# A change to a kernel

A Trainium2 kernel in Tile. Each change is traced through the code before it is run; then its result is given, and at the end why.

## The inputs

From the reference program:

~~~python
kernel_name = 'mk_gps_d1_gnn_r16_01db31'
~~~

The reference program's inputs, by name, type and shape:

~~~text
x: float32 [3125, 256]
src: int32 [53125]
dst: int32 [53125]
edge_weight: float32 [53125]
L0_gnn_W: float32 [256, 256]
L0_gnn_b: float32 [256]
L0_mix_Wq: float32 [256, 256]
L0_mix_Wk: float32 [256, 256]
L0_mix_Wv: float32 [256, 256]
L0_mix_Wm: float32 [256, 256]
L0_mix_W1: float32 [512, 512]
L0_mix_W2: float32 [512, 256]
L0_mix_g1: float32 [256]
L0_mix_b1: float32 [256]
L0_mix_g2: float32 [256]
L0_mix_b2: float32 [256]
L0_ffn_gate_w: float32 [256, 16]
L0_ffn_gate_b: float32 [16]
L0_ffn_w1: float32 [16, 256, 512]
L0_ffn_w2: float32 [16, 256, 512]
L0_ffn_w3: float32 [16, 512, 256]
~~~

## The kernel

This version passes the check below. Parts that the changes do not touch are left out, as marked.

~~~python
from contextlib import ExitStack, nullcontext
import concourse.bass as bass
import concourse.tile as tile
from concourse import mybir
from concourse._compat import with_exitstack
from concourse.masks import make_identity
F32 = mybir.dt.float32
BF16 = mybir.dt.bfloat16
I32 = mybir.dt.int32
AF = mybir.ActivationFunctionType
ALU = mybir.AluOpType
AX = mybir.AxisListType
PSUM = bass.MemoryType.PSUM
DRAM = bass.MemoryType.DRAM
N = 3125
C = 256
E = 53125
P = 128
V = 125
NT = N // V
H = 8
D = C // H
NE = 16
F = 512
LANES = 128
NU = (2 * N + NE * (LANES - 1)) // LANES
PAIRS = NU // 2
NL = 2 * PAIRS + NE
PAIR_STEPS = (0, 20, PAIRS)
ODD_STEPS = (0, 5, 9, NE)
EARLY = 6
EARLY_TILES = 15
XW = C + 2
EJ = E // V
GN = 5
NG = N // GN
GC = NG // V
WIN = 128
PARTS = ((0, 4), (4, 8), (8, 16), (16, NT))
RND = 12582912.0
ATT_EPS = 1e-6
# ... lines 42 to 49 stand in the diff
def tile_gps_layer(ctx: ExitStack, tc: tile.TileContext, a: dict, out: bass.AP):
    nc = tc.nc
    const = ctx.enter_context(tc.tile_pool(name="const", bufs=1))
    small = ctx.enter_context(tc.tile_pool(name="small", bufs=4))
    dram = ctx.enter_context(tc.tile_pool(name="dram", bufs=1, space=DRAM))
    xn_d = dram.tile([N, XW], F32, name="xn_d")
    y_d = dram.tile([NT * P, C], F32, name="y_d")
    first_d = dram.tile([NG, 1], I32, name="first_d")
    adj_d = [dram.tile([P, 25, t1 - t0, P], F32, name=f"adj_d{i}") for i, (t0, t1) in enumerate(PARTS)]
    def row_bcast(src, n, name, pool=const):
        t = pool.tile([P, n], F32, name=name)
        nc.gpsimd.dma_start(t, bass.AP(tensor=src.tensor, offset=src.offset, ap=[[0, P], [1, n]]))
        return t
    def rsqrt(var, n):
        v = small.tile([P, 13], F32, name="rs_v")[:, :n]
        hv = small.tile([P, 13], F32, name="rs_h")[:, :n]
        bits = small.tile([P, 13], I32, name="rs_b")[:, :n]
# ... lines 67 to 70 left out
        nc.vector.tensor_scalar(bits, v.bitcast(I32), 1, None, op0=ALU.logical_shift_right)
        nc.vector.tensor_scalar(y.bitcast(I32), bits, -1.0, float(0x5F3759DF), op0=ALU.mult, op1=ALU.add)
        for _ in range(3):
# ... lines 74 to 81 left out
    def rounded(to, src, by, shift):
        nc.vector.tensor_scalar(to, src, 1.0 / by, -shift / by, op0=ALU.mult, op1=ALU.add)
        nc.vector.tensor_scalar(to, to, RND, RND, op0=ALU.add, op1=ALU.subtract)
    def placed(node, pool, shape, name):
        hi = pool.tile(shape, F32, name=f"{name}_a")
        rounded(hi, node, 125.0, 62.0)
        r = pool.tile(shape, F32, name=f"{name}_r")
        nc.vector.scalar_tensor_tensor(r, hi, -125.0, node, op0=ALU.mult, op1=ALU.add)
        t = pool.tile(shape, F32, name=f"{name}_t")
        rounded(t, r, 5.0, 2.0)
        nc.vector.scalar_tensor_tensor(r, t, -5.0, r, op0=ALU.mult, op1=ALU.add)
        row = pool.tile(shape, F32, name=f"{name}_p")
        nc.vector.scalar_tensor_tensor(row, r, 25.0, hi, op0=ALU.mult, op1=ALU.add)
        return t, r, row
    ident = const.tile([128, 128], F32, name="ident")
    make_identity(nc, ident)
    x_all = const.tile([P, NT, C], F32, name="x_all")
    iota_p = const.tile([128, P], F32, name="iota_p")
    nc.gpsimd.iota(iota_p, pattern=[[1, P]], base=0, channel_multiplier=0, allow_small_or_imprecise_dtypes=True)
    ones = const.tile([P, P], F32, name="ones")
    nc.gpsimd.memset(ones, 1.0)
    before = const.tile([V, V], F32, name="before")
    nc.gpsimd.affine_select(out=before, in_=ones[:V, :V], pattern=[[1, V]], compare_op=ALU.is_gt, fill=0.0,
                            base=0, channel_multiplier=-1)
    half_w = ExitStack()
    w_mix = half_w.enter_context(tc.tile_pool(name="w_mix", bufs=1, side="right"))
    work = half_w.enter_context(tc.tile_pool(name="work", bufs=3, side="right"))
    keys = w_mix.tile([128, 25, 13, 2, 2], BF16, name="keys")
    wgts = w_mix.tile([128, 25, 13, 3, 2], BF16, name="wgts")
    iota_2 = const.tile([128, P, 2], BF16, name="iota_2")
    nc.gpsimd.tensor_copy(iota_2, iota_p[:, :, None].to_broadcast([128, P, 2]))
    loops = const.tile([1, 1], I32, name="loops")
    logits = const.tile([P, NT, NE], F32, name="logits")
    mv_g = const.tile([P, NT, 2], F32, name="mv_g")
    n_more = const.tile([1, 3], I32, name="n_more")
    first = ExitStack()
    w_first = first.enter_context(tc.tile_pool(name="w_first", bufs=1))
# ... lines 119 to 140 stand in the diff
        if t == 19:
            nc.sync.dma_start(out[N:, :].rearrange("(p r) (k c) -> p (r k) c", r=2, k=2),
                              ones[:, None, :].to_broadcast([LANES, 4, P]))
    g1 = const.tile([128, 2], F32, name="g1")
    nc.gpsimd.dma_start(g1, a["g1"])
    b1 = const.tile([128, 2], F32, name="b1")
    nc.gpsimd.dma_start(b1, a["b1"])
    g2 = row_bcast(a["g2"], C, "g2", w_mix)
    gate_b = row_bcast(a["gate_b"], NE, "gate_b")
    gate_w = const.tile([128, 2, NE], F32, name="gate_w")
    nc.gpsimd.dma_start(gate_w, a["gate_w"].rearrange("(k p) e -> p k e", p=128))
    cb = w_mix.tile([P, C], F32, name="cb")
    nc.gpsimd.tensor_tensor(cb, b2, gnn_b, op=ALU.add)
    xnT = w_mix.tile([128, 2, NT * P], F32, name="xnT")
# ... lines 155 to 161 stand in the diff
    def bank_a(of=4 * P):
        return adj_ps.tile([128, 512], F32, name="pa")[:, :of].rearrange("p (i e) -> p i e", e=of // 4)
    kv = ExitStack()
    kv_ps = kv.enter_context(tc.tile_pool(name="kv_ps", bufs=1, space=PSUM))
    prep_pool = ExitStack()
    prep = prep_pool.enter_context(tc.tile_pool(name="prep", bufs=1))
    def windows():
        thr = prep.tile([V, GC], F32, name="thr")
        nc.gpsimd.iota(thr, pattern=[[GN * V, GC]], base=0, channel_multiplier=GN,
                       allow_small_or_imprecise_dtypes=True)
        heads = prep.tile([V, V], F32, name="heads")
        d0 = prep.tile([V, 1], F32, name="d0")
        nc.vector.tensor_copy(d0, dst_0)
        ins = nc.vector.tensor_scalar(heads, ident[:V, :V], d0, None, op0=ALU.mult)
        def busy(n):
            pd = bank_a()
            for i in range(n):
                nc.tensor.matmul(pd[:, i % 4, :], lhsT=ones, rhs=ones, start=True, stop=True)
# ... lines 180 to 186 stand in the diff
        shape = [V, GC, V]
        nc.vector.tensor_tensor(cmp_h, ph[:, None, :].to_broadcast(shape), thr[:, :, None].to_broadcast(shape),
                                op=ALU.is_lt)
        nc.vector.tensor_reduce(row_f, cmp_h, AX.X, ALU.add)
        nc.vector.tensor_scalar(row_f, row_f, -1.0, 0.0, op0=ALU.add, op1=ALU.max)
        row_i = prep.tile([V, GC], I32, name="row_i")
        nc.vector.tensor_copy(row_i, row_f)
        rows = prep.tile([V, GC, EJ], I32, name="rows")
        dst_v = a["dst"].rearrange("(p j) -> p j", p=V)
        for i in range(GC):
            nc.gpsimd.indirect_dma_start(out=rows[:, i, :], out_offset=None, in_=dst_v,
                                         in_offset=bass.IndirectOffsetOnAxis(ap=row_i[:, i : i + 1], axis=0))
        yield
        start_f = prep.tile([V, GC], F32, name="start_f")
        start_i = prep.tile([V, GC], I32, name="start_i")
        win = prep.tile([V, GC, WIN, 3], I32, name="win")
        for i in range(GC):
            at = slice(i, i + 1)
            cmp_r = prep.tile([V, EJ], BF16, name="cmp_r", bufs=2)
            nc.vector.tensor_tensor(cmp_r, rows[:, i, :], thr[:, at].to_broadcast([V, EJ]), op=ALU.is_lt)
            nc.vector.tensor_reduce(start_f[:, at], cmp_r, AX.X, ALU.add)
            nc.vector.scalar_tensor_tensor(start_f[:, at], row_f[:, at], float(EJ), start_f[:, at], op0=ALU.mult,
                                           op1=ALU.add)
            nc.vector.tensor_scalar(start_f[:, at], start_f[:, at], float(E - WIN), None, op0=ALU.min)
            nc.vector.tensor_copy(start_i[:, at], start_f[:, at])
            nc.gpsimd.indirect_dma_start(out=win[:, i, :, :].rearrange("p e w -> p (e w)"), out_offset=None,
                                         in_=a["edges"][:, :],
                                         in_offset=bass.IndirectOffsetOnAxis(ap=start_i[:, at], axis=0))
            if i < GC - 1:
                yield
        nc.sync.dma_start(first_d.rearrange("(i r) o -> r (i o)", r=V), start_i)
        yield
        shape = [V, GC, WIN]
        src_f = prep.tile(shape, F32, name="src_f")
        nc.vector.tensor_copy(src_f, win[:, :, :, 0])
        tile_s, _, row_s = placed(src_f, prep, shape, "src")
        yield
        dd = prep.tile(shape, F32, name="dd")
        nc.vector.tensor_tensor(dd, win[:, :, :, 1], thr[:, :, None].to_broadcast(shape), op=ALU.subtract)
        ok = prep.tile(shape, F32, name="ok")
        nc.vector.tensor_scalar(ok, dd, 0.0, None, op0=ALU.is_ge)
        nc.vector.scalar_tensor_tensor(ok, dd, float(GN - 1), ok, op0=ALU.is_le, op1=ALU.mult)
        key = prep.tile(shape, F32, name="key")
        nc.vector.scalar_tensor_tensor(key, tile_s, float(GN), dd, op0=ALU.mult, op1=ALU.add)
# ... lines 231 to 236 left out
        yield
        turned = prep.tile([128, 3, 25, 26], F32, name="turned")
        nc.gpsimd.memset(turned[:, :, :, 25:], 0.0)
        for h, of in enumerate((key, row_s, wgt)):
            for i0, n in ((0, 4), (4, 1)):
                pk = bank_a().rearrange("p i e -> p (i e)")
                for i in range(n):
                    nc.tensor.transpose(pk[:, i * V : (i + 1) * V], of[:, i0 + i, :], ident[:V, :V])
                nc.scalar.copy(turned[:, h, 5 * i0 : 5 * (i0 + n), :25],
# ... lines 246 to 249 left out
        for i in range(3):
            part = wgts.rearrange("p a b h j -> p (a b) h j")[:, :, i, :]
            nc.gpsimd.tensor_copy(part, pairs[:, 2])
            if i < 2:
                nc.gpsimd.tensor_tensor(pairs[:, 2], pairs[:, 2], part, op=ALU.subtract)
# ... lines 255 to 257 left out
        nc.vector.tensor_scalar(missed, pt, float(E), float(EJ), op0=ALU.is_lt, op1=ALU.mult)
        nc.vector.tensor_copy(loops, missed)
    def adjacency(part, ai, t, n, to):
        one = hot.tile([128, 2, 2, P, 2], BF16, name="one", bufs=4)
        wone = hot.tile([128, 2, 3, P, 2], BF16, name="wone")
        if t + 1 < NT:
            ql, w = keys[:, ai, t // 2 : t // 2 + 2], wgts[:, ai, t // 2 : t // 2 + 2]
            shape = [128, 4, P, 2]
            nc.vector.tensor_tensor(one.rearrange("p b h e j -> p (b h) e j"),
                                    iota_2[:, None, :, :].to_broadcast(shape),
                                    ql.rearrange("p b h j -> p (b h) j")[:, :, None, :].to_broadcast(shape),
                                    op=ALU.is_equal)
            shape = [128, 2, 3, P, 2]
            nc.vector.tensor_tensor(wone, one[:, :, 1:2, :, :].to_broadcast(shape),
                                    w[:, :, :, None, :].to_broadcast(shape), op=ALU.mult)
        else:
            for j in range(min(n, 2)):
                ql, w = keys[:, ai + j : ai + n : 2, t // 2, :, 0], wgts[:, ai + j : ai + n : 2, t // 2, :, 0]
                b = ql.shape[1]
                shape = [128, b, 2, P]
                nc.vector.tensor_tensor(one[:, :b, :, :, j], iota_p[:, None, None, :].to_broadcast(shape),
                                        ql[:, :, :, None].to_broadcast(shape), op=ALU.is_equal)
                shape = [128, b, 3, P]
                nc.vector.tensor_tensor(wone[:, :b, :, :, j], one[:, :b, 1:2, :, j].to_broadcast(shape),
                                        w[:, :, :, None].to_broadcast(shape), op=ALU.mult)
        pa = bank_a()
        for j in range(n):
            for i in range(3):
# ... lines 286 to 293 stand in the diff
            for t in range(t0, t1 - 3, 4):
                todo.append((part, ai, t, 4,
                             lambda d, ai=ai, t=t - t0: d[:, ai, t : t + 4, :]))
        if (t1 - t0) % 4:
            for ai in range(0, 25, 4):
                n = min(4, 25 - ai)
                todo.append((part, ai, t1 - 1, n,
# ... lines 301 to 307 stand in the diff
    less = w_mix.tile([P, NT], F32, name="less")
    v_ring = [w_mix.tile([P, 2, 129], F32, name=f"v_sb{i}") for i in range(3)]
    for v_sb in v_ring:
        nc.vector.memset(v_sb[:, :, 128:129], 1.0)
    ready = {}
    def deviations(t0, t1):
        ready[t0] = rsqrt(mv[:, t0:t1, 1], t1 - t0)
        nc.vector.tensor_scalar(by[:, t0:t1], ready[t0], 1.0, None, op0=ALU.add)
        nc.vector.scalar_tensor_tensor(less[:, t0:t1], mv[:, t0:t1, 0], -1.0, ready[t0], op0=ALU.mult, op1=ALU.mult)
    def moments(t0, t1):
        for i in range(t0, t1):
            stats(mv[:, i, :], x_all[:, i, :])
        for batch in BATCHES:
            if batch[1] == t1:
                deviations(*batch)
    pieces = windows()
    with tc.issue_after(next(pieces).ins):
        moments(*BATCHES[0])
    def normed(t):
        nonlocal rstd, r0
        for t0, t1 in BATCHES:
            if t == t0:
                rstd, r0 = ready.pop(t0), t0
        xn = work.tile([P, C], F32, name="xn", bufs=4)
        ins = nc.vector.tensor_scalar(xn, x_all[:, t, :], mv[:, t, 0:1], rstd[:, t - r0 : t - r0 + 1],
                                      op0=ALU.subtract, op1=ALU.mult)
        with tc.issue_after(ins.ins):
            for _ in range(LISTS.get(t, 0)):
                next(pieces, None)
            if t in AHEAD:
                moments(*AHEAD[t])
        ptr = a_ps.tile([128, 2, P], F32, name="tok", bufs=3)
        for k in range(2):
            nc.tensor.transpose(ptr[:, k, :], xn[:, k * 128 : (k + 1) * 128], ident)
        nc.scalar.copy(xnT[:, :, t * P : (t + 1) * P], ptr)
    def projected(t):
        cols = slice(t * P, (t + 1) * P)
        pyk = a_ps.tile([P, 2 * C], F32, name="big")
        pv = a_ps.tile([P, C], F32, name="tok", bufs=3)
        for k in range(2):
            nc.tensor.matmul(pyk, lhsT=xnT[:, k, cols], rhs=wcat[:, k, : 2 * C], start=(k == 0), stop=(k == 1))
        for k in range(2):
            last = nc.tensor.matmul(pv, lhsT=xnT[:, k, cols], rhs=wcat[:, k, 2 * C :], start=(k == 0), stop=(k == 1))
        ek = work.tile([P, C], F32, name="ek", bufs=2)
        nc.scalar.activation(ek, pyk[:, C:], AF.Exp)
        k_sb = work.tile([P, C], F32, name="k_sb")
        nc.scalar.activation(k_sb, pyk[:, C:], AF.Relu)
        nc.vector.scalar_tensor_tensor(k_sb, ek, 1.0, k_sb, op0=ALU.min, op1=ALU.add)
        v_sb = v_ring[t % 3]
        v_copy = nc.scalar.activation(v_sb[:, :, :128], pv.rearrange("p (c v) -> p c v", c=2), AF.Copy, scale=1.0 / N)
        nc.scalar.copy(y_all[:, t, :], pyk[:, :C])
        stored = nc.sync.dma_start(y_d[t * P : (t + 1) * P, :], y_all[:, t, :])
        with tc.issue_after(stored.ins):
            load_later(t)
        with tc.issue_after(v_copy.ins):
            nc.scalar.activation(x_all[:, t, :], x_all[:, t, :], AF.Identity, scale=by[:, t : t + 1],
                                 bias=less[:, t : t + 1])
        return last, k_sb, v_sb
    def summed(t, k_sb, v_sb):
# ... lines 367 to 372 stand in the diff
    for t in range(NT):
        if t == HOT:
            for _ in pieces:
                pass
            prep_pool.close()
# ... lines 378 to 456 stand in the diff
        rows = nbr.tile([P, NT - PARTS[-1][0], P], F32, name="nbr")[:, : t1 - t0, :]
        flat = adj_d[part].rearrange("q a t l -> (q a t l)")[t * size : t * size + P * (t1 - t0) * P]
        nc.sync.dma_start(rows, flat.rearrange("(p t l) -> p t l", p=P, l=P))
        return rows
    def messages(part, t, n, alone=False):
        t0, t1 = PARTS[part]
        if alone:
            pb = bank_a(2 * C)[:P].rearrange("p (a b) c -> p a (b c)", a=2)
        else:
            pb = b_ps.tile([P, 2, C], F32, name="pb")
        for i in range(n):
            rows = neighbours(part, t + i)
            for k in range(t0, t1):
                nc.tensor.matmul(pb[:, i, :], lhsT=rows[:, k - t0, :], rhs=y_all[:, k, :],
# ... lines 471 to 498 stand in the diff
            cols = slice(i * P, (i + 1) * P)
            pw = a_ps.tile([P, C], F32, name="tok", bufs=3)
            for k in range(2):
                nc.tensor.matmul(pw, lhsT=qT[:, k, cols], rhs=kvw[:, k, :], start=(k == 0), stop=(k == 1))
            stats(mv[:, i, :], pw)
            nc.scalar.copy(mw[:, i, :], pw)
            yield
        rstd = rsqrt(mv[:, :nt, 1], nt)
        mT = mix.tile([128, 2, GROUP * P], F32, name="mT", bufs=1)
        for i in range(nt):
            nc.vector.tensor_scalar(mw[:, i, :], mw[:, i, :], mv[:, i, 0:1], rstd[:, i : i + 1],
                                    op0=ALU.subtract, op1=ALU.mult)
            ptr = a_ps.tile([128, 2, P], F32, name="tok", bufs=3)
            for k in range(2):
                nc.tensor.transpose(ptr[:, k, :], mw[:, i, k * 128 : (k + 1) * 128], ident)
            for k in range(2):
                nc.scalar.activation(mT[:, k, i * P : (i + 1) * P], ptr[:, k, :], AF.Identity,
                                     bias=b1[:, k : k + 1], scale=g1[:, k : k + 1])
            yield
        hT = mix.tile([128, 4, GROUP * P], F32, name="hT", bufs=1)
        for j in range(4):
            ph = a_ps.tile([128, 512], F32, name="big")
            for k in range(4):
                rhs = xnT[:, k, c0 : c0 + w] if k < 2 else mT[:, k - 2, :w]
                nc.tensor.matmul(ph[:, :w], lhsT=w1[:, k, j * 128 : (j + 1) * 128], rhs=rhs,
# ... lines 524 to 529 stand in the diff
            po = a_ps.tile([P, C], F32, name="tok", bufs=3)
            for j in range(4):
                nc.tensor.matmul(po, lhsT=hT[:, j, i * P : (i + 1) * P], rhs=w2[:, j, :],
                                 start=(j == 0), stop=(j == 3))
            stats(mv2[:, i, :], po)
            nc.vector.scalar_tensor_tensor(hw[:, i, :], po, mv2[:, i, 0:1], g2, op0=ALU.subtract, op1=ALU.mult)
            if i < nt - 1:
                yield
        rstd = rsqrt(mv2[:, :nt, 1], nt)
        for i in range(nt):
# ... lines 540 to 560 stand in the diff
    half_w.close()
    ps.close()
    e_ps = ctx.enter_context(tc.tile_pool(name="e_ps", bufs=2, space=PSUM))
    def bank(name, bufs=2):
        return e_ps.tile([128, 2, 2 * LANES], F32, name=name, bufs=bufs)
    def bank_out():
        return bank("po", 3)
    def bank_turn():
        return bank("ptr", 1)
    def last_messages(t):
        part = len(PARTS) - 1
        t0, t1 = PARTS[part]
        rows = neighbours(part, t)
        pg = bank_out()[:, 0, :]
        for k in range(t0, t1):
            last = nc.tensor.matmul(pg, lhsT=rows[:, k - t0, :], rhs=y_all[:, k, :], start=(k == t0),
                                    stop=(k == t1 - 1))
        nc.vector.tensor_tensor(x_all[:, t, :], x_all[:, t, :], pg, op=ALU.add)
        stats(mv_g[:, t, :], x_all[:, t, :])
        nc.scalar.dma_start(out[t * V : (t + 1) * V, :], x_all[:V, t, :])
        return last
    route = ctx.enter_context(tc.tile_pool(name="route", bufs=1, side="right"))
    ew = ctx.enter_context(tc.tile_pool(name="ew", bufs=3, side="right"))
    ex = ctx.enter_context(tc.tile_pool(name="ex", bufs=2, side="right"))
    steps = ctx.enter_context(tc.tile_pool(name="steps", bufs=2, side="right"))
# ... lines 586 to 596 left out
    number = route.tile([V, NT, 2], I32, name="number")
    nc.gpsimd.iota(number, pattern=[[2 * V, NT], [1, 2]], base=1, channel_multiplier=2)
    part_i = route.tile([V, 2, NT, 2], I32, name="part_i")
# ... lines 600 to 604 left out
    nc.gpsimd.iota(spare, pattern=[[0, NL // 2], [LANES, 2]], base=N, channel_multiplier=1,
# ... lines 606 to 610 left out
    done = route.tile([V, NE], F32, name="done")
    MOST = 10
    def gate(t0, n, rows):
        rstd = rsqrt(mv_g[:, t0 : t0 + n, 1], n)
        for t in range(t0, t0 + n):
            xn = rows[:, t - t0, :C]
            nc.vector.tensor_scalar(xn, x_all[:, t, :], mv_g[:, t, 0:1], rstd[:, t - t0 : t - t0 + 1],
                                    op0=ALU.subtract, op1=ALU.mult)
            ptr = bank("ph0")[:, :, :P]
            for k in range(2):
                nc.tensor.transpose(ptr[:, k, :], xn[:, k * 128 : (k + 1) * 128], ident)
            xT = steps.tile([128, 2, P], F32, name="xT")
            nc.scalar.copy(xT, ptr)
# ... lines 624 to 627 left out
    def routing(t0, n, rows):
        tiles = slice(t0, t0 + n)
# ... lines 630 to 633 left out
        def over_e(t):
            return t[:, :, None].to_broadcast(full)
        def over_t(t):
            return t[:, None, :].to_broadcast(full)
        prb, tmp, m = step("prb", NE), step("tmp", NE), step("m")
        nc.vector.tensor_reduce(m, logits[:V, tiles, :], AX.X, ALU.max)
        nc.vector.tensor_tensor(prb, logits[:V, tiles, :], over_e(m), op=ALU.subtract)
        nc.scalar.activation(prb, prb, AF.Exp)
        yield
        nc.vector.tensor_reduce(m, prb, AX.X, ALU.add)
        nc.vector.reciprocal(m, m)
# ... lines 645 to 647 left out
        for i in range(2):
            nc.vector.tensor_reduce(val[:, :, i], prb, AX.X, ALU.max)
            nc.vector.tensor_tensor(tmp, prb, over_e(val[:, :, i]), op=ALU.is_equal)
            nc.vector.tensor_tensor(tmp, tmp, over_t(rev), op=ALU.mult)
            nc.vector.tensor_reduce(r, tmp, AX.X, ALU.max)
            nc.vector.tensor_tensor(hot[:, tiles, i, :], over_t(rev), over_e(r), op=ALU.is_equal)
            if i == 0:
                nc.vector.scalar_tensor_tensor(prb, hot[:, tiles, 0, :], -2.0, prb, op0=ALU.mult, op1=ALU.add)
            yield
        nc.vector.tensor_tensor(m, val[:, :, 0], val[:, :, 1], op=ALU.add)
        nc.vector.reciprocal(m, m)
        nc.vector.tensor_tensor(rows[:V, :, C:], val, m[:, :, None].to_broadcast([V, n, 2]), op=ALU.mult)
        for i in range(0, n, 5):
            k = min(5, n - i)
            nc.gpsimd.dma_start(xn_d.rearrange("(t p) c -> p t c", p=V)[:, t0 + i : t0 + i + k, :],
                                rows[:V, i : i + k, :])
        one = step("one", NE, dt=BF16)
        nc.vector.tensor_tensor(one, hot[:, tiles, 0, :], hot[:, tiles, 1, :], op=ALU.add)
        for i in range(n):
            nc.vector.tensor_tensor(seen[:, t0 + i + 1, :], seen[:, t0 + i, :], one[:, i, :], op=ALU.add)
        yield
        rank = bank("ph1").rearrange("p k r -> p (k r)")[:V, : n * NE].rearrange("p (t e) -> p t e", e=NE)
        nc.tensor.matmul(rank, lhsT=before_h, rhs=one, start=True, stop=False)
        nc.tensor.matmul(rank, lhsT=ones_h, rhs=seen[:, tiles, :], start=False, stop=True)
        yield
        mine = step("mine", 2, NE)
        nc.vector.tensor_tensor(mine, hot[:, tiles], rank[:, :, None, :].to_broadcast(both), op=ALU.mult)
        at = step("at", 2)
        nc.vector.tensor_reduce(at, mine, AX.X, ALU.add)
        at_i, up_i = step("at_i", 2, dt=I32), step("up_i", 2, dt=I32)
        nc.vector.tensor_copy(at_i, at)
        nc.vector.tensor_scalar(up_i, at_i, 7, None, op0=ALU.logical_shift_right)
        nc.vector.tensor_copy(ahead[:, tiles, :], up_i)
        lane = step("lane", 2, dt=BF16)
        nc.vector.scalar_tensor_tensor(lane, ahead[:, tiles, :], float(-LANES), at, op0=ALU.mult, op1=ALU.add)
        yield
        shape = [V, n, LANES, 2]
        nc.vector.tensor_tensor(lanes[:, tiles], iota_2[:V, None, :, :].to_broadcast(shape),
                                lane[:, :, None, :].to_broadcast(shape), op=ALU.is_equal)
    def counts(nt):
        total = bank("ph1")[:V, 0, :NE]
        nc.tensor.matmul(total, lhsT=ones_h, rhs=seen[:, nt, :], start=True, stop=True)
# ... lines 690 to 694 left out
    def experts_of(eid, ends, b0, n, name):
        shape = [1, n, NE]
        past = route.tile(shape, F32, name=f"past_{name}")
        nc.vector.tensor_tensor(past, b_id[:, :n, None].to_broadcast(shape), ends[0:1, None, :].to_broadcast(shape),
                                op=ALU.is_ge)
        ended = route.tile([1, n], F32, name=f"ended_{name}")
        nc.vector.tensor_reduce(ended, past, AX.X, ALU.add)
        nc.vector.tensor_scalar(eid[:, b0 : b0 + n], ended, float(NE - 1), None, op0=ALU.min)
    def own(packed, nt, bits):
        shape = [V, NT * 2, NE]
        n = nt * 2
        picked = route.tile(shape, F32, name="picked")[:, :n, :]
        shape = [V, n, NE]
        nc.vector.tensor_tensor(picked, hot.rearrange("p t i e -> p (t i) e")[:, :n, :],
                                packed[:, None, :].to_broadcast(shape), op=ALU.mult)
        mine_f = route.tile([V, NT * 2], F32, name="mine_f")[:, :n]
        nc.vector.tensor_reduce(mine_f, picked, AX.X, ALU.add)
        mine = route.tile([V, NT * 2], I32, name="mine_i")[:, :n]
        nc.vector.tensor_copy(mine, mine_f)
        kept = route.tile([V, 4, NT * 2], I32, name="kept")[:, : len(bits), :n]
        at = 0
        for i, b in enumerate(bits):
# ... lines 717 to 722 left out
    def lists(col, nt, nl, name):
        places = bank("ph1").rearrange("p k r -> p (k r)")[:LANES, : 2 * nl].rearrange("p (h l) -> p h l", h=2)
        at_once = 5
        for t0 in range(0, nt, at_once):
            tiles = slice(t0, t0 + at_once)
            shape = [V, at_once, nl, 2]
            at_u = steps.tile([V, at_once, NL, 2], BF16, name="at_u", bufs=1)[:, :, :nl, :]
            nc.vector.tensor_tensor(at_u, iota_2[:V, None, :nl, :].to_broadcast(shape),
                                    col[:, tiles, None, :].to_broadcast(shape), op=ALU.is_equal)
            numb = steps.tile([V, 2, at_once, NL, 2], BF16, name="numb", bufs=3)[:, :, :, :nl, :]
            for h in range(2):
                nc.vector.tensor_tensor(numb[:, h], at_u, parts[:, h, tiles, None, :].to_broadcast(shape), op=ALU.mult)
            yield
            for t in range(at_once):
                for i in range(2):
                    nc.tensor.matmul(places, lhsT=lanes[:, t0 + t, :, i], rhs=numb[:, :, t, :, i],
                                     start=(t0 + t + i == 0), stop=(t0 + t == nt - 1 and i == 1))
        from_i = route.tile([LANES, nl], I32, name=f"from_{name}")
        to_i = route.tile([LANES, nl], I32, name=f"to_{name}")
        which = route.tile([LANES, 2, nl], F32, name=f"which_{name}")
        low = route.tile([LANES, nl], F32, name=f"low_{name}")
        nc.scalar.copy(low, places[:, 1, :])
        got = route.tile([LANES, nl], F32, name=f"got_{name}")
        nc.vector.tensor_tensor(got, places[:, 0, :], low, op=ALU.add)
        got_i = route.tile([LANES, nl], I32, name=f"got_i_{name}")
# ... lines 748 to 750 left out
        nc.vector.scalar_tensor_tensor(empty, got, 0.0, spare.rearrange("p u r -> p (u r)")[:, :nl],
                                       op0=ALU.is_equal, op1=ALU.mult)
        nc.vector.tensor_tensor(to_i, from_i, empty, op=ALU.add)
        bit_i = route.tile([LANES, nl], I32, name=f"bit_{name}")
# ... lines 755 to 760 left out
    class Block:
# ... lines 762 to 764 left out
        def rows(self):
            self.xb = ex.tile([LANES, 2, XW], F32, name="xb", bufs=4)
            for r in range(self.n):
                at = self.of[0][:, self.u + r : self.u + r + 1]
                tc.keep_in_program_order(nc.gpsimd.indirect_dma_start(
                    out=self.xb[:, r, :], out_offset=None, in_=self.given,
                    in_offset=bass.IndirectOffsetOnAxis(ap=at, axis=0)))
        def weights(self, queue, behind):
            with tc.issue_after(behind.ins) if behind is not None else nullcontext():
                e = queue.value_load(self.eid, min_val=0, max_val=NE - 1)
            self.wt = ew.tile([128, 3, 2 * F], F32, name="wt")
            return queue.dma_start(self.wt, a["w123"][bass.ds(e, 1)].rearrange("o p (w f) -> p (o w) f", w=3))
        def turn(self):
            n, u = self.n, self.u
            ptr = bank_turn()
            for k in range(2):
                for r in range(n):
                    nc.tensor.transpose(ptr[:, k, r * LANES : (r + 1) * LANES],
                                        self.xb[:, r, k * 128 : (k + 1) * 128], ident)
            self.xT = ex.tile([128, 2, 2 * LANES], F32, name="xTb")
            nc.scalar.copy(self.xT[:, :, : n * LANES], ptr[:, :, : n * LANES])
        def up(self, half):
            w = self.n * LANES
            pre = []
            for i in range(2):
                p = bank(f"ph{i}")
                for m in range(2):
                    at = (2 * half + m) * 128
# ... lines 793 to 795 left out
                pre.append(p[:, :, :w])
            if half == 0:
                self.hid = ex.tile([128, 4, 2 * LANES], F32, name="hid")
            hid = self.hid[:, 2 * half : 2 * half + 2, :w]
# ... lines 800 to 802 left out
        def down(self):
            n, u = self.n, self.u
            with tc.issue_after(self.units.ins):
# ... lines 806 to 813 left out
            for r in range(n):
# ... lines 815 to 819 left out
                made.append(nc.gpsimd.indirect_dma_start(
                    out=out[:, :], out_offset=bass.IndirectOffsetOnAxis(ap=at, axis=0),
                    in_=yb[:, r, :], in_offset=None, compute_op=ALU.add))
            for one in made[1:]:
                tc.declare_no_dep(one.ins, made[0].ins, reason="rows of one expert")
            for add in made:
                for one in added:
                    tc.add_manual_dep(add.ins, one.ins.name, SYNC, reason="rows of another expert")
            added[:] = made
            return last
    def experts(blocks, n, have_rows=0, have_weights=0):
        loaded = None
        def fetch_rows(b):
            if have_rows <= b < n:
                blocks[b].rows()
# ... lines 835 to 842 left out
        for b in range(n):
# ... lines 844 to 853 left out
            yield last
# ... lines 855 to 857 left out
            yield last
        blocks[n - 1].down()
    def early_blocks():
        ends = sums[:, 0, :, 0, 8:]
        full_i = route.tile([V, NE], I32, name="full_i")
# ... lines 863 to 867 left out
        nc.vector.tensor_tensor(start, ends[:, 4, :], ends[:, 0, :], op=ALU.subtract)
        eid = route.tile([1, EARLY], I32, name="eid_e")
        experts_of(eid, ends[:, 4, :], 0, EARLY, "e")
        yield
        nc.vector.tensor_scalar(done, start, -1.0, float(EARLY), op0=ALU.mult, op1=ALU.add)
        nc.vector.scalar_tensor_tensor(done, done, 0.0, ends[:, 0, :], op0=ALU.max, op1=ALU.min)
        packed = route.tile([V, NE], F32, name="packed_e")
        nc.vector.scalar_tensor_tensor(packed, start, 8.0, done, op0=ALU.mult, op1=ALU.add)
# ... lines 876 to 878 left out
        yield
        behind = blocks[1].weights(nc.gpsimd, behind)
        ahead_f = ahead[:, :EARLY_TILES].rearrange("p t i -> p (t i)")
        has = route.tile([V, EARLY_TILES * 2], F32, name="has_e")
        nc.vector.scalar_tensor_tensor(has, done_o, 2.0, ahead_f, op0=ALU.mult, op1=ALU.is_gt)
        at = route.tile([V, EARLY_TILES * 2], F32, name="at_e")
        nc.vector.scalar_tensor_tensor(at, start_o, 2.0, ahead_f, op0=ALU.mult, op1=ALU.add)
        nc.vector.scalar_tensor_tensor(at, at, 1.0, has, op0=ALU.add, op1=ALU.mult)
        col = route.tile([V, EARLY_TILES, 2], BF16, name="col_e")
        nc.vector.tensor_scalar(col.rearrange("p t i -> p (t i)"), at, -1.0, None, op0=ALU.add)
        of = yield from lists(col, EARLY_TILES, 2 * EARLY, "e")
# ... lines 890 to 892 left out
        for block in blocks[:2]:
            block.rows()
# ... lines 895 to 900 left out
    for t in range(NT):
        last = last_messages(t)
        with tc.issue_after(last.ins):
            for _ in range(2):
                if under_way and next(under_way[0], "end") == "end":
                    under_way.pop(0)
        if t in gates:
            t0, n = gates[t]
            if t0 in (0, 8, 15):
                rows, r0 = steps.tile([P, MOST, XW], F32, name="rows"), t0
            gate(t0, n, rows[:, t0 - r0 :, :])
        if t in routes:
            t0, n = routes[t]
            under_way.append(routing(t0, n, rows[:, :n, :]))
# ... lines 915 to 926 left out
    t0, n = late
    late = routing(t0, n, rows[:, :n, :])
    for _ in range(4):
        next(late)
    with until(2):
        for _ in late:
# ... lines 933 to 954 left out
    nc.vector.scalar_tensor_tensor(packed, packed, 8.0, done, op0=ALU.mult, op1=ALU.add)
# ... lines 956 to 989 left out
    for _ in sure:
# ... lines 991 to 1000 left out
def kernel(**inputs):
# ... lines 1002 to 1010 left out
    edges = [given.pop("src"), given["dst"], given.pop("edge_weight").view(np.int32)]
# ... lines 1012 to 1027 left out
    rows = r.results[0]["out"][:N]
    return rows.reshape(NT, 5, 25, C).transpose(2, 0, 1, 3).reshape(N, C)
~~~

## The check

Each version is built for the chip and then run in the instruction-level simulator with its race detector on. The run must end, and the outputs must be finite and agree with the reference within bounds. A version can fail by a data race, a semaphore race, a deadlock, NaN or inf, wrong values, a read of memory that it has not written, or a refusal by the build. The simulator fills memory that was never written with NaN and refuses most reads of bytes that still belong to an earlier tile. Tile gives a tile its slot at its first write; tiles of one tag take their slots in the order in which the code first writes them, while other ready work may be reordered; a deadlock over slots is found when the kernel is built. The race detector takes semaphore waits and drains, with what follows from them, as order. Queue order serves between TensorE's matmuls and transposes, except in the row-tile case below; on another engine it does not order a compute instruction's write after an earlier compute instruction's read, whatever the distance. It also counts as data races, when nothing orders them, two engines on one PSUM bank and 32-partition quadrant, reads included; two matmuls from different row tiles of one tiling mode into one bank and quadrant; and two Pool instructions in which different Q7 cores both read or both write the same 16 partitions, the cores being counted from each operand's start partition. A wait on an engine's compute instruction covers its earlier compute instructions. Most reads of SBUF or PSUM bytes last written under another tensor's name are refused, padding included.

## Change 1, to the kernel above

~~~diff
--- before.py
+++ after.py
@@ -42,8 +42,8 @@
 LN_EPS = 1e-5
 LOADS = ((0, 2), (2, 5), (5, 10), (10, 15), (15, 20), (20, 25))
 BATCHES = ((0, 2), (2, 5), (5, 12), (12, 25))
-LISTS = {1: 1, 4: 1, 5: 2, 6: 2, 13: 1, 14: 1, 15: 1}
-AHEAD = {1: (2, 5), 2: (5, 9), 3: (9, 12), 7: (12, 16), 8: (16, 19), 9: (19, 22), 10: (22, 25)}
+LISTS = {1: 1, 6: 1, 7: 2, 8: 2, 13: 1, 14: 1, 15: 1}
+AHEAD = {1: (2, 5), 2: (5, 9), 3: (9, 12), 4: (12, 15), 6: (15, 17), 9: (17, 21), 10: (21, 25)}
 HOT = 17
 GROUP = 4
 @with_exitstack
@@ -119,22 +119,23 @@
     dst_0 = w_mix.tile([V, 1], I32, name="dst_0")
     b2 = row_bcast(a["b2"], C, "b2", w_mix)
     gnn_b = row_bcast(a["gnn_b"], C, "gnn_b", w_mix)
-    def load_x(t0, t1):
-        return nc.sync.dma_start(x_all[:, t0:t1, :], a["x"][:, t0:t1, :])
+    def load_x(queue, t0, t1):
+        return queue.dma_start(x_all[:, t0:t1, :], a["x"][:, t0:t1, :])
     wcat = w_mix.tile([128, 2, 3 * C], F32, name="wcat")
-    load_x(*LOADS[0])
+    load_x(nc.sync, *LOADS[0])
     nc.scalar.dma_start(dst_0, a["dst"].rearrange("(p j) -> p j", p=V)[:, 0:1])
     for i, name in enumerate(("gnn_WT", "Wk", "Wv")):
         nc.scalar.dma_start(wcat[:, :, i * C : (i + 1) * C], a[name].rearrange("(k p) o -> p k o", p=128))
     for batch in LOADS[1:3]:
-        load_x(*batch)
+        load_x(nc.sync, *batch)
+    load_x(nc.scalar, *LOADS[3])
     wq = w_mix.tile([128, 2, C], F32, name="wq")
     wm = w_mix.tile([128, 2, C], F32, name="wm")
     w1 = w_mix.tile([128, 4, F], F32, name="w1")
     w2 = w_mix.tile([128, 4, C], F32, name="w2")
     def load_later(t):
-        if t in (0, 1, 3):
-            load_x(*LOADS[{0: 3, 1: 4, 3: 5}[t]])
+        if t in (0, 1):
+            load_x(nc.sync, *LOADS[4 + t])
         if t in (11, 13, 15, 17):
             w, name = ((wm, "Wm"), (wq, "Wq"), (w1, "W1"), (w2, "W2"))[(t - 11) // 2]
             nc.sync.dma_start(w, a[name].rearrange("(k p) o -> p k o", p=128))
@@ -155,7 +156,11 @@
     y_all = w_first.tile([P, NT, C], F32, name="y_all")
     kvw = w_mix.tile([128, 2, C], F32, name="kvw")
     ksum = w_mix.tile([128, 2, 128], F32, name="ksum")
-    kv_bd = w_mix.tile([128, C], F32, name="kv_bd")
+    kv_bd = w_mix.tile([128, 2, 128], F32, name="kv_bd")
+    same_head = w_mix.tile([128, 128], F32, name="same_head")
+    nc.gpsimd.memset(same_head, 0.0)
+    for h in range(4):
+        nc.gpsimd.memset(same_head[h * D : (h + 1) * D, h * D : (h + 1) * D], 1.0)
     ps = ExitStack()
     adj_ps = ps.enter_context(tc.tile_pool(name="adj_ps", bufs=2, space=PSUM))
     a_ps = ps.enter_context(tc.tile_pool(name="a_ps", bufs=2, space=PSUM))
@@ -180,7 +185,6 @@
         busy(16)
         ph = bank_a()[:V, 0, :V]
         nc.tensor.matmul(ph, lhsT=ones[:V, :V], rhs=heads, start=True, stop=True)
-        busy(10)
         yield ins
         cmp_h = prep.tile([V, GC, V], F32, name="cmp_h")
         row_f = prep.tile([V, GC], F32, name="row_f")
@@ -286,8 +290,9 @@
                 nc.tensor.matmul(pa[:, j, :], lhsT=one[:, j // 2, 0, :, j % 2], rhs=wone[:, j // 2, i, :, j % 2],
                                  start=(i == 0), stop=(i == 2))
         rows = hot.tile([128, 4, P], F32, name="adj")
-        nc.scalar.copy(rows[:, :n, :], pa[:, :n, :])
+        copied = nc.scalar.copy(rows[:, :n, :], pa[:, :n, :])
         nc.sync.dma_start(to(adj_d[part]), rows[:, :n, :])
+        return copied
     todo = []
     for part, (t0, t1) in enumerate(PARTS):
         for ai in range(25):
@@ -301,7 +306,8 @@
                              lambda d, ai=ai, n=n, t=t1 - 1 - t0: d[:, ai : ai + n, t, :]))
     def adjacencies(n):
         for _ in range(min(n, len(todo))):
-            adjacency(*todo.pop(0))
+            copied = adjacency(*todo.pop(0))
+        return copied
     pkv = kv_ps.tile([128, 2, 129], F32, name="pkv")
     mv = w_mix.tile([P, NT, 2], F32, name="mv")
     by = w_mix.tile([P, NT], F32, name="by")
@@ -367,6 +373,32 @@
         for c in range(2):
             nc.tensor.matmul(pkv[:, c, :], lhsT=k_sb[:V, c * 128 : (c + 1) * 128], rhs=v_sb[:V, c, :],
                              start=(t == 0 and c == 0), stop=(t == NT - 1), skip_group_check=True)
+    groups = ((4, 4, 0), (4, 23, 5), (4, 23, 7), (4, 23, 7), (3, 23, 7), (3, 23, 7), (3, 23, 2))
+    asked_for = []
+    def asked(t0, nt):
+        w = nt * P
+        c0 = t0 * P
+        qT = mix.tile([128, 2, GROUP * P], F32, name="qT")
+        asked_for.append(qT)
+        for c in range(2):
+            pq = a_ps.tile([128, 512], F32, name="big")
+            for k in range(2):
+                nc.tensor.matmul(pq[:, :w], lhsT=wq[:, k, c * 128 : (c + 1) * 128], rhs=xnT[:, k, c0 : c0 + w],
+                                 start=(k == 0), stop=(k == 1))
+            eq = mix.tile([128, GROUP * P], F32, name="eq")
+            nc.scalar.activation(eq[:, :w], pq[:, :w], AF.Exp)
+            nc.scalar.activation(qT[:, c, :w], pq[:, :w], AF.Relu)
+            nc.vector.scalar_tensor_tensor(qT[:, c, :w], eq[:, :w], 1.0, qT[:, c, :w], op0=ALU.min, op1=ALU.add)
+            yield
+        for c in range(2):
+            pz = a_ps.tile([128, 512], F32, name="big")
+            nc.tensor.matmul(pz[:, :w], lhsT=ksum[:, c, :], rhs=qT[:, c, :w], start=True, stop=True)
+            z = mix.tile([128, GROUP * P], F32, name="eq")
+            nc.scalar.activation(z[:, :w], pz[:, :w], AF.Copy, bias=ATT_EPS / N, scale=1.0 / N)
+            nc.vector.reciprocal(z[:, :w], z[:, :w])
+            nc.vector.tensor_tensor(qT[:, c, :w], qT[:, c, :w], z[:, :w], op=ALU.mult)
+            yield
+    queries = [asked(sum(g[0] for g in groups[:i]), g[0]) for i, g in enumerate(groups)]
     rstd, r0 = None, 0
     kept = None
     normed(0)
@@ -378,79 +410,83 @@
             nbr = first.enter_context(tc.tile_pool(name="nbr", bufs=3))
             half = ExitStack()
             hot = half.enter_context(tc.tile_pool(name="hot", bufs=3))
+            mix = half.enter_context(tc.tile_pool(name="mix", bufs=2))
         if t + 1 < NT:
             normed(t + 1)
         if t >= HOT:
             adjacencies(1 if t == HOT else 2)
         last, *taken_on = projected(t)
+        if t in (22, 23):
+            next(queries[0])
         if kept is not None:
             with tc.issue_after(last.ins):
                 summed(t - 1, *kept)
         kept = taken_on
     summed(NT - 1, *kept)
-    nc.gpsimd.memset(kv_bd, 0.0)
-    nc.gpsimd.memset(ksum, 0.0)
-    for c in range(2):
-        for h in range(4):
-            r = slice(h * D, (h + 1) * D)
-            nc.vector.tensor_copy(kv_bd[r, c * 128 + h * D : c * 128 + (h + 1) * D], pkv[r, c, r])
-            nc.scalar.copy(ksum[r, c, r], pkv[r, c, 128:129].to_broadcast([D, D]))
+    shape = [128, 2, 128]
+    nc.vector.tensor_tensor(ksum, same_head[:, None, :].to_broadcast(shape), pkv[:, :, 128:129].to_broadcast(shape),
+                            op=ALU.mult)
+    nc.vector.tensor_tensor(kv_bd, same_head[:, None, :].to_broadcast(shape), pkv[:, :, :128], op=ALU.mult)
+    for _ in range(2):
+        next(queries[0])
     ptr = a_ps.tile([128, 2, 128], F32, name="tok", bufs=3)
     for c in range(2):
-        nc.tensor.transpose(ptr[:, c, :], kv_bd[:, c * 128 : (c + 1) * 128], ident)
+        nc.tensor.transpose(ptr[:, c, :], kv_bd[:, c, :], ident)
     kvT = work.tile([128, 2, 128], F32, name="msgT", bufs=1)
     nc.scalar.copy(kvT, ptr)
     for c in range(2):
         pw = a_ps.tile([P, C], F32, name="tok", bufs=3)
         nc.tensor.matmul(pw, lhsT=kvT[:, c, :], rhs=wm[:, c, :], start=True, stop=True)
         nc.scalar.copy(kvw[:, c, :], pw)
+    for _ in range(2):
+        next(queries[1])
     loop = ExitStack()
     sel = loop.enter_context(tc.tile_pool(name="sel", bufs=1))
     at_f = const.tile([V, 1], F32, name="at_f")
     nc.gpsimd.iota(at_f, pattern=[[0, 1]], base=0, channel_multiplier=1, allow_small_or_imprecise_dtypes=True)
     n_loops = nc.values_load(loops[0:1, 0:1], min_val=0, max_val=EJ)
-    with tc.For_i(0, n_loops, 1) as it:
-        r = sel.tile([V, 3], I32, name="r")
-        nc.sync.dma_start(r, a["edges"][bass.ds(it * V, V), :])
-        dst_f = sel.tile([V, 1], F32, name="l_dst")
-        nc.vector.tensor_copy(dst_f, r[:, 1:2])
-        grp = sel.tile([V, 1], F32, name="l_grp")
-        rounded(grp, dst_f, 5.0, 2.0)
-        grp_i = sel.tile([V, 1], I32, name="l_grp_i")
-        nc.vector.tensor_copy(grp_i, grp)
-        at_i = sel.tile([V, 1], I32, name="l_at")
-        nc.gpsimd.indirect_dma_start(out=at_i, out_offset=None, in_=first_d[:, :],
-                                     in_offset=bass.IndirectOffsetOnAxis(ap=grp_i[:, 0:1], axis=0))
-        past = sel.tile([V, 1], F32, name="l_past")
-        nc.vector.tensor_tensor(past, at_f, at_i, op=ALU.subtract)
-        nc.vector.tensor_scalar(at_f, at_f, float(V), None, op0=ALU.add)
-        took = sel.tile([V, 1], F32, name="l_took")
-        nc.vector.tensor_scalar(took, past, 0.0, None, op0=ALU.is_ge)
-        nc.vector.scalar_tensor_tensor(took, past, float(WIN), took, op0=ALU.is_lt, op1=ALU.mult)
-        nc.vector.tensor_scalar(took, took, -1.0, 1.0, op0=ALU.mult, op1=ALU.add)
-        nc.vector.tensor_tensor(took, took, r.bitcast(F32)[:, 2:3], op=ALU.mult)
-        t_d, _, p_d = placed(dst_f, sel, [V, 1], "ld")
-        nc.vector.scalar_tensor_tensor(t_d, t_d, float(P), p_d, op0=ALU.mult, op1=ALU.add)
-        row_d = sel.tile([V, 1], I32, name="l_row")
-        nc.vector.tensor_copy(row_d, t_d)
-        g = sel.tile([V, C], F32, name="l_g")
-        nc.gpsimd.indirect_dma_start(out=g, out_offset=None, in_=y_d[:, :],
-                                     in_offset=bass.IndirectOffsetOnAxis(ap=row_d[:, 0:1], axis=0))
-        src1 = sel.tile([V, 1], F32, name="l_src")
-        nc.vector.tensor_copy(src1, r[:, 0:1])
-        t_s, _, p_s = placed(src1, sel, [V, 1], "ls")
-        nc.vector.scalar_tensor_tensor(p_s, t_s, 1000.0, p_s, op0=ALU.mult, op1=ALU.add)
-        for t in range(NT):
-            one = sel.tile([V, P], F32, name="l_one")
-            nc.vector.tensor_scalar(one, iota_p[:V, :], p_s, took, op0=ALU.is_equal, op1=ALU.mult)
-            pg = a_ps.tile([P, C], F32, name="tok", bufs=3)
-            nc.tensor.matmul(pg, lhsT=one, rhs=g, start=True, stop=True)
-            nc.vector.tensor_tensor(x_all[:, t, :], x_all[:, t, :], pg, op=ALU.add)
-            nc.vector.tensor_scalar(p_s, p_s, -1000.0, None, op0=ALU.add)
+    with tc.If(n_loops > 0):
+        with tc.For_i(0, n_loops, 1) as it:
+            r = sel.tile([V, 3], I32, name="r")
+            nc.sync.dma_start(r, a["edges"][bass.ds(it * V, V), :])
+            dst_f = sel.tile([V, 1], F32, name="l_dst")
+            nc.vector.tensor_copy(dst_f, r[:, 1:2])
+            grp = sel.tile([V, 1], F32, name="l_grp")
+            rounded(grp, dst_f, 5.0, 2.0)
+            grp_i = sel.tile([V, 1], I32, name="l_grp_i")
+            nc.vector.tensor_copy(grp_i, grp)
+            at_i = sel.tile([V, 1], I32, name="l_at")
+            nc.gpsimd.indirect_dma_start(out=at_i, out_offset=None, in_=first_d[:, :],
+                                         in_offset=bass.IndirectOffsetOnAxis(ap=grp_i[:, 0:1], axis=0))
+            past = sel.tile([V, 1], F32, name="l_past")
+            nc.vector.tensor_tensor(past, at_f, at_i, op=ALU.subtract)
+            nc.vector.tensor_scalar(at_f, at_f, float(V), None, op0=ALU.add)
+            took = sel.tile([V, 1], F32, name="l_took")
+            nc.vector.tensor_scalar(took, past, 0.0, None, op0=ALU.is_ge)
+            nc.vector.scalar_tensor_tensor(took, past, float(WIN), took, op0=ALU.is_lt, op1=ALU.mult)
+            nc.vector.tensor_scalar(took, took, -1.0, 1.0, op0=ALU.mult, op1=ALU.add)
+            nc.vector.tensor_tensor(took, took, r.bitcast(F32)[:, 2:3], op=ALU.mult)
+            t_d, _, p_d = placed(dst_f, sel, [V, 1], "ld")
+            nc.vector.scalar_tensor_tensor(t_d, t_d, float(P), p_d, op0=ALU.mult, op1=ALU.add)
+            row_d = sel.tile([V, 1], I32, name="l_row")
+            nc.vector.tensor_copy(row_d, t_d)
+            g = sel.tile([V, C], F32, name="l_g")
+            nc.gpsimd.indirect_dma_start(out=g, out_offset=None, in_=y_d[:, :],
+                                         in_offset=bass.IndirectOffsetOnAxis(ap=row_d[:, 0:1], axis=0))
+            src1 = sel.tile([V, 1], F32, name="l_src")
+            nc.vector.tensor_copy(src1, r[:, 0:1])
+            t_s, _, p_s = placed(src1, sel, [V, 1], "ls")
+            nc.vector.scalar_tensor_tensor(p_s, t_s, 1000.0, p_s, op0=ALU.mult, op1=ALU.add)
+            for t in range(NT):
+                one = sel.tile([V, P], F32, name="l_one")
+                nc.vector.tensor_scalar(one, iota_p[:V, :], p_s, took, op0=ALU.is_equal, op1=ALU.mult)
+                pg = a_ps.tile([P, C], F32, name="tok", bufs=3)
+                nc.tensor.matmul(pg, lhsT=one, rhs=g, start=True, stop=True)
+                nc.vector.tensor_tensor(x_all[:, t, :], x_all[:, t, :], pg, op=ALU.add)
+                nc.vector.tensor_scalar(p_s, p_s, -1000.0, None, op0=ALU.add)
     loop.close()
     kv.close()
     b_ps = ps.enter_context(tc.tile_pool(name="b_ps", bufs=1, space=PSUM))
-    mix = half.enter_context(tc.tile_pool(name="mix", bufs=2))
     def neighbours(part, t):
         t0, t1 = PARTS[part]
         size = 125 * (t1 - t0) * P
@@ -471,28 +507,9 @@
                                  start=(k == t0 and i == 0), stop=(k == t1 - 1), skip_group_check=True)
         nc.vector.tensor_tensor(x_all[:, t : t + n, :], x_all[:, t : t + n, :], pb[:, :n, :], op=ALU.add)
     early = [(part, t, min(2, NT - t)) for part in range(len(PARTS) - 1) for t in range(0, NT, 2)]
-    def mixer(t0, nt):
+    def mixer(t0, nt, qT, following):
         w = nt * P
         c0 = t0 * P
-        qT = mix.tile([128, 2, GROUP * P], F32, name="qT")
-        for c in range(2):
-            pq = a_ps.tile([128, 512], F32, name="big")
-            for k in range(2):
-                nc.tensor.matmul(pq[:, :w], lhsT=wq[:, k, c * 128 : (c + 1) * 128], rhs=xnT[:, k, c0 : c0 + w],
-                                 start=(k == 0), stop=(k == 1))
-            eq = mix.tile([128, GROUP * P], F32, name="eq")
-            nc.scalar.activation(eq[:, :w], pq[:, :w], AF.Exp)
-            nc.scalar.activation(qT[:, c, :w], pq[:, :w], AF.Relu)
-            nc.vector.scalar_tensor_tensor(qT[:, c, :w], eq[:, :w], 1.0, qT[:, c, :w], op0=ALU.min, op1=ALU.add)
-            yield
-        for c in range(2):
-            pz = a_ps.tile([128, 512], F32, name="big")
-            nc.tensor.matmul(pz[:, :w], lhsT=ksum[:, c, :], rhs=qT[:, c, :w], start=True, stop=True)
-            z = mix.tile([128, GROUP * P], F32, name="eq")
-            nc.scalar.activation(z[:, :w], pz[:, :w], AF.Copy, bias=ATT_EPS / N, scale=1.0 / N)
-            nc.vector.reciprocal(z[:, :w], z[:, :w])
-            nc.vector.tensor_tensor(qT[:, c, :w], qT[:, c, :w], z[:, :w], op=ALU.mult)
-            yield
         mv = small.tile([P, GROUP, 2], F32, name="mv_m")
         mw = mix.tile([P, GROUP, C], F32, name="mw")
         for i in range(nt):
@@ -524,6 +541,8 @@
                                  start=(k == 0), stop=(k == 3))
             nc.scalar.activation(hT[:, j, :w], ph[:, :w], AF.Relu)
             yield
+            if next(following, "end") != "end":
+                yield
         mv2 = small.tile([P, GROUP, 2], F32, name="mv_m2")
         hw = mix.tile([P, GROUP, C], F32, name="mw")
         for i in range(nt):
@@ -540,21 +559,28 @@
             xt = x_all[:, t0 + i, :]
             nc.vector.scalar_tensor_tensor(xt, hw[:, i, :], rstd[:, i : i + 1], xt, op0=ALU.mult, op1=ALU.add)
     t = 0
-    for nt, n_adj, n_early in ((4, 10, 0), (4, 22, 6), (4, 22, 7), (4, 22, 7), (3, 22, 6), (3, 22, 7), (3, 22, 2)):
-        pieces = 3 * nt + 8
-        if t in (8, 12):
-            for k in range(0, 12) if t == 8 else range(12, NT):
-                nc.gpsimd.tensor_tensor(x_all[:, k, :], x_all[:, k, :], cb, op=ALU.add)
+    biased = 0
+    for g, (nt, n_adj, n_early) in enumerate(groups):
+        following = queries[g + 1] if g + 1 < len(groups) else iter(())
+        pieces = 3 * nt + 3 + {0: 2, len(groups) - 1: 0}.get(g, 4)
+        later = 6 if g == 1 else 0
         i = 0
-        for p, _ in enumerate(mixer(t, nt)):
+        for p, _ in enumerate(mixer(t, nt, asked_for[g], following)):
             while i < n_adj and i * pieces < (p + 1) * n_adj:
-                adjacencies(1)
+                copied = adjacencies(1)
                 i += 1
-                if i * n_early // n_adj > (i - 1) * n_early // n_adj:
+                if g > 1 and biased < NT:
+                    with tc.issue_after(copied.ins):
+                        nc.gpsimd.tensor_tensor(x_all[:, biased, :], x_all[:, biased, :], cb, op=ALU.add)
+                    biased += 1
+                done = [max(k - later, 0) * n_early // (n_adj - later) for k in (i - 1, i)]
+                if done[1] > done[0]:
                     messages(*early.pop(0))
-        adjacencies(n_adj - i)
+        if i < n_adj:
+            adjacencies(n_adj - i)
         t += nt
-    adjacencies(len(todo))
+    if todo:
+        adjacencies(len(todo))
     for i, m in enumerate(early):
         messages(*m, alone=i % 3 > 0)
     half.close()
~~~

### Trace

1. Hunks, in order.
 - `LISTS` and `AHEAD` move slices of `windows()` and of `moments`.
 - `load_x` takes a queue. `LOADS[3]` goes up front on `nc.scalar`, `LOADS[4]` and `LOADS[5]` at t = 0 and 1.
 - `kv_bd` becomes [128, 2, 128]. `same_head` is new in `w_mix`: one Pool memset to 0 and four to 1.0.
 - `busy(10)` goes.
 - `adjacency` and `adjacencies` return the ScalarE copy.
 - `asked` is split from `mixer` as generators. `mix` opens at HOT.
 - `ksum` and `kv_bd` are built by two masked multiplies from `pkv`.
 - `For_i` is put inside `tc.If`.
 - The group loop has new counts, `following`, and a `cb` add per tile.

2. Are all moments computed once, after their load? `AHEAD` gives 2-5, 5-9, 9-12, 12-15, 15-17, 17-21, 21-25, and `moments(*BATCHES[0])` gives 0-2, so all 25 tiles are covered. The ends 5, 12 and 25 fire `deviations`. `normed(5)` needs `ready[5]`, made in `normed(3)`. `normed(12)` needs the last batch, made in `normed(10)`. Tiles 10-14 load before the loop. Tiles 15-19 load in `projected(0)` and are first read by `normed(6)`, traced at t = 5. Tiles 20-24 load in `projected(1)` and are first read in `normed(9)`. Every load is traced before its reader.

3. Does `windows()` lose a slice? The `LISTS` sum was 9 and is 1+1+2+2+1+1+1 = 9, and `for _ in pieces` empties it at HOT. The slices use `prep`, closed only after that. `busy(10)` wrote a PSUM tile that nobody read, so its removal takes no consumer with it.

4. Can `copied` be unbound? `todo` holds 25 + 25 + 50 + 50 + 7 = 157. The HOT loop takes 1 at t = 17 and 2 for t = 18..24, 15 in all, leaving 142. The groups take 4 + 6·23 = 142. No call meets an empty list, and the trailing calls are guarded by `if i < n_adj` and `if todo`.

5. Does an early message read an `adj_d` part before it is written? Part 0 needs 25 entries, parts 0-1 need 50, parts 0-2 need 100. After g = 0, 19 are done. In g = 1, `max(k - 6, 0) * 5 // 17` first reaches 1 at k = 10, when 29 are done. The first part 1 message is number 14. Five come in g = 1 and seven in g = 2, so it is the second of g = 3, after 65 + 7 = 72. Part 2 starts with message 27. By the end of g = 4 there are 26 messages and 111 entries, so it comes after 115. The 35 messages of the groups leave 4 of 39 for the final loop. The written data always comes first in trace order.

6. Generator handshakes. `asked` has 4 yields, each after its work. Group 0: two at t = 22 and 23, two after `ksum` is written. Those first two need `wq`, loaded at t = 13, and `xnT` tiles 0-3. Group 1: two before the loop, two in the j loop of `mixer` 0, then "end". For g = 1..5, the four j trips run all four parts of the next query, so `asked_for[g + 1]` exists and is normalised before its mixer. Yields in `mixer`: 4 + 4 + 4 + 3 = 15 for nt = 4, plus 2, 4 or 0, which agrees with `pieces`. `mix` is a closure name bound at t = 17, before the first `next`.

7. Slots. "qT" has two: group 2 takes group 0's slot in `mixer` 1, after `mixer` 0's `pw` matmuls. Group 3 takes group 1's in `mixer` 2, after `mixer` 1's. "eq" and "big" are each read out within their piece, so no tile is held over a later first write. PSUM stays at 2 + (2 + 3) + 1 = 8 banks.

8. Space: `mix` now coexists with `sel`. Bytes per partition: const about 30336; small about 1.7 K (some tiles are in left-out lines); `w_mix` about 66.9 K with `same_head`; `work` 10240; `y_all` 25600; `nbr` 13824; `hot` 8192 + 9216 + 6144 = 23552; `mix` 8192 + 4096 + 8192 + 4096 + 8192 = 32768; `sel` about 2080. The sum is about 207000 against about 212,800. Around 6000 bytes remain. The stack order const, first, half, loop still closes in reverse.

9. Masked multiplies. `ksum[p, c, q] = same_head[p, q] * pkv[p, c, 128]` equals the old 32 × 32 block fill, and zero elsewhere. `kv_bd` likewise keeps `pkv[r, c, r]`. `pkv` is written on 128 partitions and all 258 columns, so 0 × value is finite. Each instruction has one PSUM and one SBUF input on VectorE, both starting at partition 0, which the Trainium skill's PSUM page allows. The four-way split of ScalarE and VectorE access is gone. The transposes read `kv_bd[:, c, :]`, the same bytes as before.

10. `same_head`: can the block memsets race with the zero memset? `same_head[32:64, 32:64]` starts at partition 32, so counted from its start core 0 writes 32-47, where core 2 wrote zeros. These are different Q7 cores on the same partitions, the hazard that the check names for two Pool instructions that both write them. A completion wait is needed. The code writes none, but both accesses are to one Tile tile, and Tile records write-after-write and emits the semaphores. Here that tracking gives the same-engine wait. The four blocks are disjoint from one another. No printed line suppresses the dependency (`declare_no_dep` is used only on expert adds). This remains the riskiest place.

11. `cb` adds: `g > 1` gives 23 tiles in g = 2 and 2 in g = 3, so `biased` reaches 25. The adds commute with messages and residuals, all before `last_messages`. Operands are SBUF, full 128 partitions. `copied` is a ScalarE instruction, so the block puts no same-engine edge on a Pool add; the data order comes from Tile. The local name `done` is later rebound to a tile before use.

12. `tc.If(n_loops > 0)`: the tiles first written inside (`sel`, "tok") are not read outside. `x_all` and `at_f` were written before it. With zero trips the body leaves `x_all` as it stood, as `For_i` did. `loops` is written by `windows()` at HOT at the latest. Nesting a loop in a conditional is unusual, and the printed lines show nothing it breaks.

13. Weighing: counts, orders and values agree everywhere. The riskiest new access is the overlapping Pool memsets of `same_head`, closed by Tile's write-after-write tracking on that tile; a data race would be the first alternative, then a build refusal on space. The forecast is a pass.

Verdict before the run: it passes the check (chance of passing: 77 in 100).

### Result

The version passed the check.

## Why change 1 passed

A near version produced NaN or inf:

~~~text
NonfiniteError: adj_d0_66 has 2560 nan elements, 3.90625%
~~~

From that version to this one:

~~~diff
--- before.py
+++ after.py
@@ -563,5 +563,6 @@
     for g, (nt, n_adj, n_early) in enumerate(groups):
         following = queries[g + 1] if g + 1 < len(groups) else iter(())
-        pieces = 3 * nt + 3 + (0, 2, 4)[min(g + 1, len(groups) - 1 - g, 2) if g else 1]
+        pieces = 3 * nt + 3 + {0: 2, len(groups) - 1: 0}.get(g, 4)
+        later = 6 if g == 1 else 0
         i = 0
         for p, _ in enumerate(mixer(t, nt, asked_for[g], following)):
@@ -573,5 +574,6 @@
                         nc.gpsimd.tensor_tensor(x_all[:, biased, :], x_all[:, biased, :], cb, op=ALU.add)
                     biased += 1
-                if i * n_early // n_adj > (i - 1) * n_early // n_adj:
+                done = [max(k - later, 0) * n_early // (n_adj - later) for k in (i - 1, i)]
+                if done[1] > done[0]:
                     messages(*early.pop(0))
         if i < n_adj:
~~~

The easiest break is a message read from `adj_d` before its last block is stored. Part 0 has 25 entries. The main loop makes 15 and group 0 makes 4, so group 1 of `groups`, `(4, 23, 5)`, starts with 19. The near version tested `i * n_early // n_adj`, which first reaches 1 at i = 5 (25 // 23), with 24 entries traced. The block with `ai` = 24 was missing.

The message fits exactly. `neighbours(0, 0)` reads 128·4·128 = 65536 elements. One q holds 25·4·128 = 12800, so the read spans five whole q's, each lacking 4·128 = 512 elements. That gives 2560, or 3.90625%, in `adj_d0`.

With `later = 6 if g == 1 else 0`, `max(k - later, 0) * n_early // (n_adj - later)` first reaches 1 at k = 10 (20 // 17), after 29 entries. The rule comes from the code and the message: Tile can order a read only behind writes traced before it, and never-written memory is NaN in the simulator. The kernel before the change was protected by group 0's 10 adjacencies, 15 + 10 = 25. The new `pieces` form only changes pacing and does not move this count.

The trace in hindsight. The forecast was right. Step 5 decided it: it counted 19 entries before group 1, the first message at k = 10 with 29 done, and the later thresholds 72 and 115. All of these recount correctly. Step 10's doubt about the overlapping `same_head` memsets and step 12's about `tc.If` around `For_i` are settled for the checker only; neither was run on a chip. The riskiest place it named was `same_head`, while the near run broke at the place closed in step 5. The space sum in step 8 rests partly on left-out tiles.

To carry over. When work that produces DRAM blocks is rescheduled between groups, count the blocks traced before the first read of each part, at the exact trip where the pacing formula first fires.
